# Output stores moved to the sync queue, shorter scalar-engine row loop, fused normalisation of the last row blocks, and a new split of the last adjacency chunk

A Trainium2 kernel in raw Bass, reviewed for correctness before it was run.

## The reference

~~~python
import numpy as np
import jax
import jax.numpy as jnp
def _softmax(x, axis=-1):
    return jax.nn.softmax(x, axis=axis)
def _gelu(x):
    return jax.nn.gelu(x, approximate=True)
def _silu(x):
    return jax.nn.silu(x)
def _sigmoid(x):
    return jax.nn.sigmoid(x)
def _layernorm(x, axis=-1, eps=1e-05):
    m = jnp.mean(x, axis=axis, keepdims=True)
    v = jnp.var(x, axis=axis, keepdims=True)
    return (x - m) / jnp.sqrt(v + eps)
def _scatter_add(tgt, idx, src, axis=0):
    return tgt.at[idx].add(src)
def _segment_sum(src, seg, n):
    return jax.ops.segment_sum(src, seg, n)
kernel_name = 'mk_adj_resnorm_d1_adj_r2_907d80'
def setup_inputs(seed: int=0):
    np.random.seed(seed)
    _w = jnp.asarray
    def _rec_inputs():
        import jax
        import jax.numpy as jnp
        _gk = jax.random.key(seed)
        x = -0.000929 + 1 * jax.random.normal(jax.random.fold_in(_gk, 1), (8192, 64), jnp.float32)
        _w = (1.0 + jnp.arange(8192, dtype=jnp.float32)) ** (-0.5)
        _w = _w / _w.mean()
        _pij = jnp.clip(0.000244141 * _w[:, None] * _w[None, :], 0.0, 1.0)
        _a = jax.random.uniform(jax.random.fold_in(_gk, 2), (8192, 8192)) < _pij
        _a = jnp.logical_or(_a, jnp.eye(8192, dtype=bool))
        _af = _a.astype(jnp.float32)
        _af = _af * jax.random.uniform(jax.random.fold_in(_gk, 3), (8192, 8192), jnp.float32, 0.05, 1)
        adj = _af
        return (x, adj)
    x, adj = _rec_inputs()
    def _L0_gnn_setup():
        import jax, jax.numpy as jnp
        import numpy as np
        P_DROP = 0.1
        key = jax.random.key(seed)
        k1, k2, k3 = jax.random.split(key, 3)
        N, D = (8192, 64)
        x = jax.random.normal(k1, (N, D), dtype=jnp.float32)
        adj = jax.random.uniform(k2, (N, N), dtype=jnp.float32)
        u = jax.random.uniform(k3, (N, D), dtype=jnp.float32)
        return {'x': x, 'adj': adj, 'u': u}
    _L0_gnn_all = _L0_gnn_setup()
    _L0_gnn_in = {k: v for k, v in _L0_gnn_all.items() if k in ('u',)}
    del _L0_gnn_all
    return {'x': x, 'adj': adj, 'L0_gnn_u': _L0_gnn_in['u']}
def reference(x, adj, L0_gnn_u):
    import jax
    import jax.numpy as jnp
    def _L0_gnn_ref(x, adj, u):
        import jax, jax.numpy as jnp
        import numpy as np
        P_DROP = 0.1
        keep = (u >= P_DROP).astype(x.dtype)
        x_drop = x * keep / (1.0 - P_DROP)
        return jnp.matmul(adj, x_drop)
    x = _layernorm(x + _L0_gnn_ref(x, adj, L0_gnn_u), axis=-1)
    return x
_drawn_inputs = setup_inputs
def setup_inputs(seed=0):
    import zlib
    import numpy as np
    out = dict(_drawn_inputs(seed))
    spreads = {}
    factors = {}
    for name, (base, spread) in spreads.items():
        noise = np.random.default_rng([zlib.crc32(name.encode()), seed]).standard_normal(out[name].shape)
        drawn = base * np.exp(spread * noise) if base else spread * noise
        out[name] = jnp.asarray(drawn.astype(out[name].dtype))
    for name, factor in factors.items():
        out[name] = (out[name] * factor).astype(out[name].dtype)
    return out
~~~

## The kernel before

This version passed the check below.

~~~python
import concourse.bass as bass
from concourse import mybir
from contextlib import ExitStack
N = 8192
D = 64
P = 128
NB = N // P
COLS = 512
CHUNKS = N // COLS
J = COLS // P
SLOTS = 2
PB = NB // SLOTS
NARROW = 2
LAST_J = J // NARROW
LAST_COLS = LAST_J * P
LAST_PB = PB * COLS // LAST_COLS
LAST_SLOTS = NB // LAST_PB
FINAL = CHUNKS - 2 + NARROW
GROUP = 4
RING = 5
HALF = PB // 2
ROWS = (CHUNKS - 1) * SLOTS
HALVES = NB // HALF
P_DROP = 0.1
KEEP = 1.0 - P_DROP
EPS = 1e-5
PARTS = ((26, 21, 17), (14, 11, 9, 8, 6, 5, 4, 3, 2, 2))
def graph_layernorm(nc, x, adj, adj_last, u, out):
    fp32 = mybir.dt.float32
    ALU = mybir.AluOpType
    ACT = mybir.ActivationFunctionType
    AX_X = mybir.AxisListType.X
    ctx = ExitStack()
    with ctx:
        def sb(name, shape):
            return ctx.enter_context(nc.sbuf_tensor(name, shape, fp32))
        def pb(name, shape):
            return ctx.enter_context(nc.psum_tensor(name, shape, fp32))
        def sem(name):
            return ctx.enter_context(nc.semaphore(name))
        ring = sb("ring", [P, RING * HALF, COLS])
        x_sb = sb("x_sb", [P, NB, D])
        xdrop = sb("xdrop", [P, NB, D])
        node_sum = sb("node_sum", [P, 2, NB])
        late_free = sb("late_free", [P, 1])
        fold = sb("fold", [P, D])
        lift = sb("lift", [P, P])
        eps = sb("eps", [P, 1])
        eps_lifted = sb("eps_lifted", [P, 1])
        sums_T = sb("sums_T", [P, COLS])
        y = sb("y", [P, J, D])
        squares = sb("squares", [P, J, D])
        square_sum = sb("square_sum", [P, J])
        std = sb("std", [P, J])
        rstd = sb("rstd", [P, J])
        acc = [pb(f"acc{i}", [P, COLS]) for i in range(2)]
        folded = pb("folded", [P, J, D])
        lifted = pb("lifted", [P, LAST_J, COLS])
        narrow = ring[:, :, :].rearrange("p b i -> p (b i)").rearrange("p (b i) -> p b i", i=LAST_COLS)
        parts = [(m, sum(sizes[:n]), size) for m, sizes in enumerate(PARTS) for n, size in enumerate(sizes)]
        row_in = [sem(f"row_in{w}") for w in range(RING)]
        wrap_in = sem("wrap_in")
        late_in = sem("late_in")
        part_in = [sem(f"part_in{n}") for n in range(len(parts))]
        x_in = sem("x_in")
        u_in = sem("u_in")
        half_used = sem("half_used")
        narrow_done = sem("narrow_done")
        sums_copied = sem("sums_copied")
        half_copied = sem("half_copied")
        folded_ready = sem("folded_ready")
        y_ready = sem("y_ready")
        dropped = sem("dropped")
        fold_zero = sem("fold_zero")
        fold_half = sem("fold_half")
        fold_ready = sem("fold_ready")
        lift_zero = sem("lift_zero")
        lift_ready = sem("lift_ready")
        eps_ready = sem("eps_ready")
        masked = sem("masked")
        node_sum_ready = sem("node_sum_ready")
        x_centred = sem("x_centred")
        squares_ready = sem("squares_ready")
        var_ready = sem("var_ready")
        last_var = [sem(f"last_var{j}") for j in range(LAST_J)]
        std_ready = sem("std_ready")
        rstd_ready = sem("rstd_ready")
        rows_ready = sem("rows_ready")
        stored = sem("stored")
        block = ctx.enter_context(nc.Block())
        @block.sync
        def _(sp):
            sp.dma_start(x_sb[:, :, :], x[:, :, :]).then_inc(x_in, 16)
            sp.dma_start(xdrop[:, :, :], u[:, :, :]).then_inc(u_in, 16)
            def load(r, w, first, halves, arrived):
                place = (2 * w + first) % RING
                sp.dma_start(ring[:, place * HALF:(place + halves) * HALF, :],
                             adj[r, :, first * HALF:(first + halves) * HALF, :]).then_inc(arrived, 16)
            def whole(r, w):
                load(r, w, 0, 2, row_in[w])
            def wrapped(r, w):
                sp.wait_ge(half_used, r * 2 - (RING - 1))
                load(r, w, 0, 1, row_in[w])
                sp.wait_ge(half_used, r * 2 - (RING - 2))
                load(r, w, 1, 1, wrap_in)
            WRAP = RING // 2
            whole(0, 0)
            whole(1, 1)
            load(2, WRAP, 0, 1, row_in[WRAP])
            sp.wait_ge(half_used, 1)
            load(2, WRAP, 1, 1, wrap_in)
            for w in range(WRAP + 1, RING):
                sp.wait_ge(half_used, w * 2 - (RING - 2))
                whole(w, w)
            with sp.Fori(1, ROWS // RING - 1) as t:
                for w in range(RING):
                    r = t * RING + w
                    if w == WRAP:
                        wrapped(r, w)
                    else:
                        sp.wait_ge(half_used, r * 2 - (RING - 2))
                        whole(r, w)
            for w in range(RING):
                r = ROWS - RING + w
                if w == WRAP:
                    wrapped(r, w)
                elif w < RING - 1:
                    sp.wait_ge(half_used, r * 2 - (RING - 2))
                    whole(r, w)
                else:
                    sp.wait_ge(half_used, r * 2 - (RING - 2))
                    load(r, w, 0, 1, row_in[w])
                    load(r, w, 1, 1, late_in)
            for n, (m, b, size) in enumerate(parts):
                end = (m * LAST_PB + b + size - 1) // (2 * HALF)
                sp.wait_ge(half_used, 2 * ROWS - (RING - 1) + end)
                sp.dma_start(narrow[:, m * LAST_PB + b:m * LAST_PB + b + size, :],
                             adj_last[m, :, b:b + size, :]).then_inc(part_in[n], 16)
            sp.wait_ge(rows_ready, FINAL + LAST_J)
            sp.dma_start(out[:, NB - LAST_J:NB, :], x_sb[:, NB - LAST_J:NB, :]).then_inc(stored, 16)
        @block.gpsimd
        def _(pool):
            nc.gpsimd.memset(late_free[:, :], 0.0).then_inc(late_in, (ROWS // RING - 1) * 16)
            nc.gpsimd.memset(eps[:, :], EPS).then_inc(eps_ready, 1)
            nc.gpsimd.memset(eps_lifted[:, :], EPS * KEEP * KEEP).then_inc(eps_ready, 1)
            nc.gpsimd.memset(fold[:, :], 0.0).then_inc(fold_zero, 1)
            pool.wait_ge(fold_zero, 1)
            nc.gpsimd.affine_select(out=fold[:, :], in_=fold[:, :], compare_op=ALU.not_equal, fill=1.0, base=0,
                                    pattern=[[-1, D]], channel_multiplier=1).then_inc(fold_half, 1)
            pool.wait_ge(fold_half, 1)
            nc.gpsimd.affine_select(out=fold[:, :], in_=fold[:, :], compare_op=ALU.not_equal, fill=1.0, base=-D,
                                    pattern=[[-1, D]], channel_multiplier=1).then_inc(fold_ready, 1)
            nc.gpsimd.memset(lift[:, :], 0.0).then_inc(lift_zero, 1)
            pool.wait_ge(lift_zero, 1)
            nc.gpsimd.affine_select(out=lift[:, :], in_=lift[:, :], compare_op=ALU.not_equal, fill=KEEP, base=0,
                                    pattern=[[-1, P]], channel_multiplier=1).then_inc(lift_ready, 1)
        @block.tensor
        def _(pe):
            def products(i, piece, k0, blocks, cols):
                for b in range(blocks):
                    k = k0 + b
                    h = k % 2
                    last = nc.tensor.matmul(acc[i][D * h:D * h + D, 0:cols], xdrop[:, k, :], piece[:, b, :],
                                            start=(k < 2), stop=(k >= NB - 2))
                return last
            def fold_rows(c, nj=J):
                pe.wait_ge(sums_copied, c + 1)
                for j in range(nj):
                    last = nc.tensor.matmul(folded[:, j, :], sums_T[:, j * P:j * P + P], fold[:, :],
                                            start=True, stop=True)
                last.then_inc(folded_ready, 1)
            pe.wait_ge(fold_ready, 1)
            with pe.Fori(0, (CHUNKS - 1) // RING) as f:
                for v in range(RING):
                    for n in range(HALVES):
                        h = v * HALVES + n
                        cycle = f * (HALVES // 2) + h // (2 * RING)
                        w = h % (2 * RING) // 2
                        if h % 2 == 0:
                            pe.wait_ge(row_in[w], cycle * 16 + 16)
                        elif w == RING // 2:
                            pe.wait_ge(wrap_in, cycle * 16 + 16)
                        elif w == RING - 1:
                            pe.wait_ge(late_in, cycle * 16 + 16)
                        if v == 0:
                            pe.wait_ge(dropped, n + 1)
                        place = h % RING
                        products(0, ring[:, place * HALF:(place + 1) * HALF, :], n * HALF, HALF,
                                 COLS).then_inc(half_used, 1)
                    fold_rows(f * RING + v)
            for m in range(NARROW):
                for n, (of, k0, size) in enumerate(parts):
                    if of != m:
                        continue
                    pe.wait_ge(part_in[n], 16)
                    b = m * LAST_PB + k0
                    last = products(1 - m, narrow[:, b:b + size, :], k0, size, LAST_COLS)
                    if k0 + size == NB:
                        last.then_inc(narrow_done, 1)
                    if m and k0 == 0:
                        fold_rows(CHUNKS - 1, nj=LAST_J)
                        pe.wait_ge(lift_ready, 1)
                        pe.wait_ge(x_centred, HALVES)
                        for j in range(LAST_J):
                            nc.tensor.matmul(lifted[:, j, 0:D], lift[:, :], x_sb[:, NB - LAST_J + j, :],
                                             start=True, stop=False)
            pe.wait_ge(sums_copied, FINAL + 1)
            nc.tensor.matmul(lifted[:, 0, 0:D], sums_T[:, 0:P], fold[:, :],
                             start=False, stop=True).then_inc(folded_ready, 1)
            pe.wait_ge(half_copied, 1)
            nc.tensor.matmul(lifted[:, 1, 0:D], sums_T[:, P:2 * P], fold[:, :],
                             start=False, stop=True).then_inc(folded_ready, 1)
        @block.scalar
        def _(act):
            act.wait_ge(eps_ready, 2)
            def spread(c, nj=J):
                act.wait_ge(var_ready, c + 1)
                nc.scalar.activation(std[:, 0:nj], square_sum[:, 0:nj], ACT.Sqrt, bias=eps[:, :],
                                     scale=1.0 / D).then_inc(std_ready, 1)
            def wide(c, again=True):
                act.wait_ge(half_used, c * HALVES + HALVES)
                if again:
                    act.wait_ge(folded_ready, c)
                nc.scalar.copy(sums_T[:, :], acc[0][:, :]).then_inc(sums_copied, 1)
                spread(c)
            def store(c, first, blocks):
                act.wait_ge(rows_ready, c + 1)
                act.dma_start(out[:, bass.ds(first, blocks), :], x_sb[:, bass.ds(first, blocks), :]).then_inc(stored, 16)
            wide(0, again=False)
            for c in range(1, GROUP):
                wide(c)
            store(3, 0, GROUP * J)
            with act.Fori(1, CHUNKS // GROUP - 1) as g:
                for n in range(GROUP):
                    wide(g * GROUP + n)
                store(g * GROUP + (GROUP - 1), g * (GROUP * J), GROUP * J)
            for n in range(GROUP - 1):
                wide(CHUNKS - GROUP + n)
            act.wait_ge(narrow_done, 1)
            act.wait_ge(folded_ready, CHUNKS - 1)
            nc.scalar.copy(sums_T[:, 0:LAST_COLS], acc[1][:, 0:LAST_COLS]).then_inc(sums_copied, 1)
            spread(CHUNKS - 1, LAST_J)
            store(CHUNKS - 1, NB - GROUP * J, GROUP * J - LAST_J)
            act.wait_ge(narrow_done, 2)
            act.wait_ge(folded_ready, FINAL)
            nc.scalar.copy(sums_T[:, 0:P], acc[0][:, 0:P]).then_inc(sums_copied, 1)
            nc.scalar.copy(sums_T[:, P:2 * P], acc[0][:, P:2 * P]).then_inc(half_copied, 1)
            for j in range(LAST_J):
                act.wait_ge(folded_ready, FINAL + 1 + j)
                nc.scalar.activation(squares[:, j, :], lifted[:, j, 0:D], ACT.Square,
                                     accum_out=square_sum[:, j:j + 1]).then_inc(last_var[j], 1)
            for j in range(LAST_J):
                act.wait_ge(last_var[j], 1)
                nc.scalar.activation(std[:, j:j + 1], square_sum[:, j:j + 1], ACT.Sqrt, bias=eps_lifted[:, :],
                                     scale=1.0 / D).then_inc(std_ready, 1)
            act.wait_ge(stored, 16 * (CHUNKS // GROUP + 1))
        @block.vector
        def _(dve):
            def quarter(q):
                return slice(q * HALF, q * HALF + HALF)
            def centre(out, in_, q, which, ready):
                n = which * HALVES + q + 1
                nc.vector.reduce_sum(node_sum[:, which, quarter(q)], in_[:, quarter(q), :],
                                     AX_X).then_inc(node_sum_ready, 1)
                dve.wait_ge(node_sum_ready, n)
                sums = node_sum[:, which, quarter(q)].unsqueeze(2).to_broadcast([P, HALF, D])
                nc.vector.scalar_tensor_tensor(out=out[:, quarter(q), :], in0=sums, scalar=-1.0 / D,
                                               in1=in_[:, quarter(q), :], op0=ALU.mult,
                                               op1=ALU.add).then_inc(ready, 1)
            dve.wait_ge(x_in, 16)
            dve.wait_ge(u_in, 16)
            for q in range(HALVES):
                nc.vector.scalar_tensor_tensor(out=xdrop[:, quarter(q), :], in0=xdrop[:, quarter(q), :], scalar=P_DROP,
                                               in1=x_sb[:, quarter(q), :], op0=ALU.is_ge,
                                               op1=ALU.mult).then_inc(masked, 1)
                dve.wait_ge(masked, q + 1)
                centre(xdrop, xdrop, q, 0, dropped)
            for q in range(HALVES):
                centre(x_sb, x_sb, q, 1, x_centred)
            dve.wait_ge(x_centred, HALVES)
            def per_row(v, nj):
                return v[:, 0:nj].unsqueeze(2).to_broadcast([P, nj, D])
            def normalise(c, block0, nj=J):
                dve.wait_ge(folded_ready, c + 1)
                nc.vector.scalar_tensor_tensor(out=y[:, 0:nj, :], in0=folded[:, 0:nj, :],
                                               scalar=1.0 / KEEP, in1=x_sb[:, bass.ds(block0, nj), :],
                                               op0=ALU.mult, op1=ALU.add).then_inc(y_ready, 1)
                dve.wait_ge(y_ready, c + 1)
                nc.vector.tensor_tensor(squares[:, 0:nj, :], y[:, 0:nj, :], y[:, 0:nj, :],
                                        ALU.mult).then_inc(squares_ready, 1)
                dve.wait_ge(squares_ready, c + 1)
                nc.vector.reduce_sum(square_sum[:, 0:nj], squares[:, 0:nj, :], AX_X).then_inc(var_ready, 1)
                dve.wait_ge(std_ready, c + 1)
                nc.vector.reciprocal(rstd[:, 0:nj], std[:, 0:nj]).then_inc(rstd_ready, 1)
                dve.wait_ge(rstd_ready, c + 1)
                nc.vector.tensor_tensor(x_sb[:, bass.ds(block0, nj), :], y[:, 0:nj, :], per_row(rstd, nj),
                                        ALU.mult).then_inc(rows_ready, 1)
                dve.wait_ge(rows_ready, c + 1)
            with dve.Fori(0, CHUNKS - 1) as c:
                normalise(c, c * J)
            normalise(CHUNKS - 1, NB - J, nj=LAST_J)
            for j in range(LAST_J):
                dve.wait_ge(std_ready, FINAL + 1 + j)
                nc.vector.reciprocal(rstd[:, j:j + 1], std[:, j:j + 1]).then_inc(rstd_ready, 1)
                dve.wait_ge(rstd_ready, FINAL + 1 + j)
                nc.vector.tensor_scalar_mul(x_sb[:, NB - LAST_J + j, :], lifted[:, j, 0:D],
                                            rstd[:, j:j + 1]).then_inc(rows_ready, 1)
def kernel(x, adj, L0_gnn_u):
    import numpy as np
    import concourse.bacc as bacc
    from concourse.bass_utils import run_bass_kernel_spmd
    nc = bacc.Bacc("TRN2", target_bir_lowering=False, num_devices=1)
    fp32 = mybir.dt.float32
    a = np.asarray(adj).reshape(P, CHUNKS, J, P, SLOTS, PB)[:, :CHUNKS - 1].transpose(1, 4, 3, 5, 2, 0)
    z = np.asarray(adj).reshape(P, CHUNKS, NARROW, LAST_J, P, LAST_SLOTS, LAST_PB)[:, -1].transpose(1, 4, 3, 5, 2, 0)
    arrays = {
        "x": np.ascontiguousarray(x).reshape(P, NB, D),
        "adj": np.ascontiguousarray(a).reshape((CHUNKS - 1) * SLOTS, P, PB, COLS),
        "adj_last": np.ascontiguousarray(z).reshape(SLOTS, P, LAST_PB, LAST_COLS),
        "u": np.ascontiguousarray(L0_gnn_u).reshape(P, NB, D),
    }
    args = [nc.dram_tensor(n, v.shape, fp32, kind="ExternalInput").ap() for n, v in arrays.items()]
    out = nc.dram_tensor("out", (P, NB, D), fp32, kind="ExternalOutput").ap()
    graph_layernorm(nc, *args, out)
    r = run_bass_kernel_spmd(nc, [arrays], core_ids=[0])
    return r.results[0]["out"].reshape(N, D)
~~~

## The change

The change simplifies the output path and the kernel tail. The grouped stores on the scalar queue become two stores on the sync queue, so the scalar engine's row work collapses into one plain loop over chunks. The last two row blocks are normalised together: one Sqrt over both variances, one reciprocal and one broadcast multiply in place of a per-block sequence. The last half-chunk of the adjacency is loaded in eight pieces instead of ten, for fewer DMAs near the end.

~~~diff
--- before.py
+++ after.py
@@ -15,17 +15,16 @@
 LAST_COLS = LAST_J * P
 LAST_PB = PB * COLS // LAST_COLS
 LAST_SLOTS = NB // LAST_PB
 FINAL = CHUNKS - 2 + NARROW
-GROUP = 4
 RING = 5
 HALF = PB // 2
 ROWS = (CHUNKS - 1) * SLOTS
 HALVES = NB // HALF
 P_DROP = 0.1
 KEEP = 1.0 - P_DROP
 EPS = 1e-5
-PARTS = ((26, 21, 17), (14, 11, 9, 8, 6, 5, 4, 3, 2, 2))
+PARTS = ((26, 21, 17), (15, 12, 10, 8, 7, 5, 4, 3))
 def graph_layernorm(nc, x, adj, adj_last, u, out):
     fp32 = mybir.dt.float32
     ALU = mybir.AluOpType
     ACT = mybir.ActivationFunctionType
@@ -81,9 +80,9 @@
         node_sum_ready = sem("node_sum_ready")
         x_centred = sem("x_centred")
         squares_ready = sem("squares_ready")
         var_ready = sem("var_ready")
-        last_var = [sem(f"last_var{j}") for j in range(LAST_J)]
+        last_var = sem("last_var")
         std_ready = sem("std_ready")
         rstd_ready = sem("rstd_ready")
         rows_ready = sem("rows_ready")
         stored = sem("stored")
@@ -135,10 +134,13 @@
                 end = (m * LAST_PB + b + size - 1) // (2 * HALF)
                 sp.wait_ge(half_used, 2 * ROWS - (RING - 1) + end)
                 sp.dma_start(narrow[:, m * LAST_PB + b:m * LAST_PB + b + size, :],
                              adj_last[m, :, b:b + size, :]).then_inc(part_in[n], 16)
-            sp.wait_ge(rows_ready, FINAL + LAST_J)
+            sp.wait_ge(rows_ready, FINAL)
+            sp.dma_start(out[:, 0:NB - LAST_J, :], x_sb[:, 0:NB - LAST_J, :]).then_inc(stored, 16)
+            sp.wait_ge(rows_ready, FINAL + 1)
             sp.dma_start(out[:, NB - LAST_J:NB, :], x_sb[:, NB - LAST_J:NB, :]).then_inc(stored, 16)
+            sp.wait_ge(stored, 32)
         @block.gpsimd
         def _(pool):
             nc.gpsimd.memset(late_free[:, :], 0.0).then_inc(late_in, (ROWS // RING - 1) * 16)
             nc.gpsimd.memset(eps[:, :], EPS).then_inc(eps_ready, 1)
@@ -222,39 +224,26 @@
                 if again:
                     act.wait_ge(folded_ready, c)
                 nc.scalar.copy(sums_T[:, :], acc[0][:, :]).then_inc(sums_copied, 1)
                 spread(c)
-            def store(c, first, blocks):
-                act.wait_ge(rows_ready, c + 1)
-                act.dma_start(out[:, bass.ds(first, blocks), :], x_sb[:, bass.ds(first, blocks), :]).then_inc(stored, 16)
             wide(0, again=False)
-            for c in range(1, GROUP):
+            with act.Fori(1, CHUNKS - 1) as c:
                 wide(c)
-            store(3, 0, GROUP * J)
-            with act.Fori(1, CHUNKS // GROUP - 1) as g:
-                for n in range(GROUP):
-                    wide(g * GROUP + n)
-                store(g * GROUP + (GROUP - 1), g * (GROUP * J), GROUP * J)
-            for n in range(GROUP - 1):
-                wide(CHUNKS - GROUP + n)
             act.wait_ge(narrow_done, 1)
             act.wait_ge(folded_ready, CHUNKS - 1)
             nc.scalar.copy(sums_T[:, 0:LAST_COLS], acc[1][:, 0:LAST_COLS]).then_inc(sums_copied, 1)
             spread(CHUNKS - 1, LAST_J)
-            store(CHUNKS - 1, NB - GROUP * J, GROUP * J - LAST_J)
             act.wait_ge(narrow_done, 2)
             act.wait_ge(folded_ready, FINAL)
             nc.scalar.copy(sums_T[:, 0:P], acc[0][:, 0:P]).then_inc(sums_copied, 1)
             nc.scalar.copy(sums_T[:, P:2 * P], acc[0][:, P:2 * P]).then_inc(half_copied, 1)
             for j in range(LAST_J):
                 act.wait_ge(folded_ready, FINAL + 1 + j)
                 nc.scalar.activation(squares[:, j, :], lifted[:, j, 0:D], ACT.Square,
-                                     accum_out=square_sum[:, j:j + 1]).then_inc(last_var[j], 1)
-            for j in range(LAST_J):
-                act.wait_ge(last_var[j], 1)
-                nc.scalar.activation(std[:, j:j + 1], square_sum[:, j:j + 1], ACT.Sqrt, bias=eps_lifted[:, :],
-                                     scale=1.0 / D).then_inc(std_ready, 1)
-            act.wait_ge(stored, 16 * (CHUNKS // GROUP + 1))
+                                     accum_out=square_sum[:, j:j + 1]).then_inc(last_var, 1)
+            act.wait_ge(last_var, LAST_J)
+            nc.scalar.activation(std[:, 0:LAST_J], square_sum[:, 0:LAST_J], ACT.Sqrt, bias=eps_lifted[:, :],
+                                 scale=1.0 / D).then_inc(std_ready, 1)
         @block.vector
         def _(dve):
             def quarter(q):
                 return slice(q * HALF, q * HALF + HALF)
@@ -298,14 +287,13 @@
                 dve.wait_ge(rows_ready, c + 1)
             with dve.Fori(0, CHUNKS - 1) as c:
                 normalise(c, c * J)
             normalise(CHUNKS - 1, NB - J, nj=LAST_J)
-            for j in range(LAST_J):
-                dve.wait_ge(std_ready, FINAL + 1 + j)
-                nc.vector.reciprocal(rstd[:, j:j + 1], std[:, j:j + 1]).then_inc(rstd_ready, 1)
-                dve.wait_ge(rstd_ready, FINAL + 1 + j)
-                nc.vector.tensor_scalar_mul(x_sb[:, NB - LAST_J + j, :], lifted[:, j, 0:D],
-                                            rstd[:, j:j + 1]).then_inc(rows_ready, 1)
+            dve.wait_ge(std_ready, FINAL + 1)
+            nc.vector.reciprocal(rstd[:, 0:LAST_J], std[:, 0:LAST_J]).then_inc(rstd_ready, 1)
+            dve.wait_ge(rstd_ready, FINAL + 1)
+            nc.vector.tensor_tensor(x_sb[:, NB - LAST_J:NB, :], lifted[:, :, 0:D], per_row(rstd, LAST_J),
+                                    ALU.mult).then_inc(rows_ready, 1)
 def kernel(x, adj, L0_gnn_u):
     import numpy as np
     import concourse.bacc as bacc
     from concourse.bass_utils import run_bass_kernel_spmd
~~~

## The check

The check is the build for the chip, then a run in the instruction-level simulator with its race detector on. The run must end, and the outputs must be finite and agree with the reference within bounds. The ways it can end:

A. it passes
B. a data race: two accesses to the same memory (SBUF, PSUM or DRAM) that nothing orders, a PSUM bank conflict among them
C. a semaphore race: a wait that different increments can meet, or an increment or clear that is not ordered with a wait and can change what the wait sees
D. deadlock or hang: instructions wait on each other for ever, whether the build finds the cycle, the simulator stops, or the run times out
E. NaN or inf turns up in an output or on the way
F. wrong values: finite, but they differ from the reference by more than the check allows
G. a read of memory that was never written or still holds another tile's data, or an access out of bounds
H. the build refuses the kernel: no space, an operand or instruction that the hardware rules do not allow, or a check of the builder such as low-precision accumulation
I. the chip stops the program with an error

## The review, before the run

Constants: CHUNKS=16, J=4, LAST_J=2, FINAL=16, RING=5, HALF=16, ROWS=30, HALVES=4.

**Piece split.** 26+21+17=64 and 15+12+10+8+7+5+4+3=64. `part_in` is sized by `len(parts)`, now 11. Ring place `end` was last used by half 55+end, and the load waits `half_used >= 56+end`. A piece that spans two places waits for the later one. `start=(k < 2)` falls inside the first piece, and `narrow_done` rises twice. Safe.

**Scalar loop.** `act.Fori(1, CHUNKS - 1)` covers chunks 1 to 14 after `wide(0, again=False)`, the same set as before. `half_used` reaches 60, and `wide(14)` waits for 60. `sums_T` is rewritten only after `folded_ready >= c`. `folded` is rewritten only after a copy that follows `var_ready`, so DVE has read it. Safe.

**Stores.** `rows_ready` gets 15 increments from the loop, one from `normalise(15)` and one from the fused tail, 17 in all. SP waits 16 for blocks 0:62 and 17 for 62:64. The byte ranges are disjoint, and `stored >= 32` is the full total. Safe.

**Fused tail.** `std_ready` is 16 after chunk 15 and 17 after the fused Sqrt, matching `FINAL + 1`. `rstd_ready` also reaches 17. `last_var` is raised only by ACT and awaited at its full count of 2. The shapes are [128,2,64] throughout. Only one input is in PSUM, and both matmul groups are finished by `folded_ready` 18. Scaling by KEEP and `eps_lifted` are unchanged.

**`squares` and `square_sum`.** ACT overwrites them after `spread(15)` waited for `var_ready >= 16`, so DVE's reduction is complete. Safe across engines.

**`std`, the least trusted place.** In the loop, ACT writes `std` for chunk c after `var_ready >= c+1`. That increment follows DVE's reciprocal of chunk c-1 in DVE order, so the reuse is ordered.

The tail breaks this pattern. `spread(15)` writes `std[:, 0:2]`, and DVE reads it in `nc.vector.reciprocal(rstd[:, 0:nj], std[:, 0:nj])`. ACT then overwrites the same bytes with `nc.scalar.activation(std[:, 0:LAST_J], square_sum[:, 0:LAST_J], ACT.Sqrt, ...)`. The tail variances come from ACT's own Square instructions, so there is no `var_ready` wait before this write.

ACT's remaining waits after `spread(15)` are `narrow_done` 2, `folded_ready` 16, 17 and 18, and `last_var` 2. The first two semaphores are raised by PE. After `fold_rows(15)`, PE waits on `lift_ready`, `x_centred` (early DVE work), `part_in`, `sums_copied` 17 and `half_copied`. The piece loads behind `part_in` wait only on `half_used`, which PE raises. None of these follows DVE's chunk-15 reciprocal.

That reciprocal publishes itself through `rstd_ready` 16 and then `rows_ready` 16. Only DVE and SP now wait on those. Before the change, `store(CHUNKS - 1, ...)` made ACT run `act.wait_ge(rows_ready, 16)` ahead of the tail, which ordered the read before the overwrite. Removing the store removed that edge.

In time the reciprocal will probably run long before the final Sqrt, so the values should be right. No semaphore chain says so, however, and a detector that follows ordering should report a write-after-read conflict on `std` between VectorE and ScalarE. Waiting for `rows_ready >= FINAL` on ACT before the last Sqrt, or a separate tail `std`, would close it.

No deadlock was found. SP issues every piece load before waiting on `rows_ready`, and DVE's tail depends only on ACT and PE. No new unwritten reads or bounds errors appear.

Chances: A 17%, B 74%, C 4%, D 1%, E 0.5%, F 1%, G 0.5%, H 1.5%, I 0.5%.
Forecast: B

## The result

The version failed with a data race.

~~~text
RaceCondition: Single-core race (core 0)
WRITE(std) without proper synchronization with prior op READ(std) which is DVE instruction #99, but this WRITE is only synchronized with DVE instructions through #98.
Prior Instruction I-856 : DVE Reciprocal wait:S[std_ready]>=16 out=[dt.float32@rstd_set:[[4, 128], [1, 2]]] in=[dt.float32@std_set:[[4, 128], [1, 2]]]  update:S[rstd_ready]++1
Current Instruction I-783 : ACT Activation wait:S[last_var]>=2 out=[dt.float32@std_set:[[4, 128], [1, 2]]] in=[dt.float32@square_sum_set:[[4, 128], [1, 2]], dt.float32@eps_lifted_set:[[1, 128], [1, 1]], 0.015625, 0] func=ActivationFunctionType.Sqrt  update:S[std_ready]++1
~~~

## The repair

A later version passed the same check. Against the failing version:

~~~diff
--- before.py
+++ after.py
@@ -240,6 +240,7 @@
                 act.wait_ge(folded_ready, FINAL + 1 + j)
                 nc.scalar.activation(squares[:, j, :], lifted[:, j, 0:D], ACT.Square,
                                      accum_out=square_sum[:, j:j + 1]).then_inc(last_var, 1)
+            act.wait_ge(rstd_ready, FINAL)
             act.wait_ge(last_var, LAST_J)
             nc.scalar.activation(std[:, 0:LAST_J], square_sum[:, 0:LAST_J], ACT.Sqrt, bias=eps_lifted[:, :],
                                  scale=1.0 / D).then_inc(std_ready, 1)
~~~

## Why

The fault is a write-after-read conflict on `std` between ScalarE and VectorE, and it lies in the last two uses of that buffer.

**Order of events.** CHUNKS is 16 and FINAL is 16. `spread(CHUNKS - 1, LAST_J)` makes ACT wait for `var_ready` 16, write `std[:, 0:2]` and raise `std_ready` to 16. VectorE, in `normalise(CHUNKS - 1, NB - J, nj=LAST_J)`, then reads those two columns with `nc.vector.reciprocal(rstd[:, 0:nj], std[:, 0:nj])`. That is the prior instruction in the message, a Reciprocal with `wait:S[std_ready]>=16`.

ACT goes on to the tail and issues `nc.scalar.activation(std[:, 0:LAST_J], square_sum[:, 0:LAST_J], ACT.Sqrt, ...)`. That is the current instruction, with `wait:S[last_var]>=2`. It writes the same two columns.

**What ACT knows about DVE by then.** The last semaphore raised late by DVE on which ACT waited is `var_ready` 16. The `reduce_sum` of chunk 15 raises it, and that is the DVE operation just before the reciprocal. This fits the message: the write is "only synchronized with DVE instructions through #98", while the read is #99.

ACT's later waits are `narrow_done` 2, `folded_ready` 16, 17 and 18, and `last_var` 2. PE raises the first two and ACT raises the third. PE's own waits in that stretch lead back to ACT copies, piece loads, the Pool setup and early DVE centring. None of them follows the chunk-15 reciprocal.

**Where the edge went.** Before the change, `store(CHUNKS - 1, NB - GROUP * J, GROUP * J - LAST_J)` ran on the ACT queue between `spread` and the tail. Its first line, `act.wait_ge(rows_ready, c + 1)`, was a wait for 16. DVE raises `rows_ready` to 16 in the multiply that waits for `rstd_ready` 16, so that wait came after the reciprocal. It was written to guard a store, but it also guarded the reuse of `std`. Moving the store to SP took the wait off ACT.

In the loop the reuse needs no such wait. `var_ready` c+1 comes after DVE's reciprocal of chunk c-1. The tail variances come from ACT's own Square instructions, so no `var_ready` wait above 16 stands before the last Sqrt.

**The repair.** It is one line, `act.wait_ge(rstd_ready, FINAL)`, placed before the last Sqrt. The loop raises `rstd_ready` 15 times and `normalise(15)` raises it once more. The only further increment comes from the fused reciprocal, which waits for `std_ready` 17 and so for the Sqrt behind this wait. The value 16 therefore means exactly that the chunk-15 reciprocal has completed.

The new wait cannot deadlock. That reciprocal needs `std_ready` 16, which ACT raises in `spread(15)`, earlier in ACT's code than the wait.

This cures the fault, because it adds the missing order between the two accesses. The later version passed the same check, and the repair has no unrelated lines. The fused tail, the new `PARTS` and the two SP stores stayed as they were, so none of them needed changing for the check.

The evidence does not show whether the failing version's outputs were wrong, since the output printed is only the race report.

## On a chip

By the code the hazard is real: if the chunk-15 reciprocal were late, blocks 60 and 61 would be scaled with the last two blocks' deviations, silently. The Trainium skill's architecture overview says that engines run independently and are ordered only by semaphores. In time ACT's two copies, PE's closing matmuls and two Squares stand between the two writes of `std`, so harm looks unlikely, but nothing shown measures it on a chip.

## The review in hindsight

The review was right in letter, buffer and pair of instructions. The deciding step was listing every wait ACT still had after `spread(15)`, following `narrow_done` and `folded_ready` back through PE's own waits, and finding that "None of these follows DVE's chunk-15 reciprocal."

It also compared the tail with the loop, where `var_ready` orders the reuse, and saw that the tail's variances never pass through DVE. It named the deleted `rows_ready` wait as the edge that was lost.

The review proposed waiting for `rows_ready >= FINAL`. The repair waits for `rstd_ready` 16 instead, which comes one DVE instruction earlier and is enough. The separate tail `std` that the review also named was not run. No real flaw stands out.

## What to carry to other kernels

When a store or other consumer moves to another engine's queue, list the waits that leave the old queue with it, and ask which buffers those waits also protected. Check each buffer that is rewritten in a tail separately from the loop: a semaphore that orders the reuse in the loop may have no counterpart where the tail takes its input from another engine. For each overwrite, name the last read on each other engine and find a wait, direct or through a chain of semaphores, that can be met only once that read has completed; an increment from the instruction just before the read is one too early.
